# A change to a kernel

A Trainium2 kernel in raw Bass. Each change is traced through the code before it is run; then its result is given, and at the end why.

## The inputs

From the reference program:

~~~python
kernel_name = 'mk_gps_d2_gnn_r16_e1eab3'
~~~

The reference program's inputs, by name, type and shape:

~~~text
x: float32 [3125, 256]
src: int32 [50000]
dst: int32 [50000]
edge_weight: float32 [50000]
L0_gnn_W1: float32 [256, 256]
L0_gnn_b1: float32 [256]
L0_gnn_W2: float32 [256, 256]
L0_gnn_b2: float32 [256]
L0_mix_w_qkv: float32 [768, 256, 5]
L0_mix_bn_gamma: float32 [768]
L0_mix_bn_beta: float32 [768]
L0_mix_w_dw: float32 [768, 1, 5]
L0_mix_w_pw: float32 [768, 32, 1]
L0_mix_w_res: float32 [256, 512, 1]
L0_mix_b_res: float32 [256]
L0_ffn_Wr: float32 [256, 8]
L0_ffn_br: float32 [8]
L0_ffn_W1: float32 [8, 256, 512]
L0_ffn_b1: float32 [8, 512]
L0_ffn_W2: float32 [8, 512, 256]
L0_ffn_b2: float32 [8, 256]
L0_ffn_gamma: float32 [256]
L0_ffn_beta: float32 [256]
L1_gnn_W1: float32 [256, 1024]
L1_gnn_b1: float32 [1024]
L1_gnn_W2: float32 [1024, 256]
L1_gnn_b2: float32 [256]
L1_mix_kln_weight: float32 [8, 1, 32]
L1_mix_kln_bias: float32 [8, 1, 32]
L1_mix_vln_weight: float32 [8, 1, 32]
L1_mix_vln_bias: float32 [8, 1, 32]
L1_ffn_gate_w: float32 [256, 16]
L1_ffn_gate_b: float32 [16]
L1_ffn_w1: float32 [16, 256, 512]
L1_ffn_b1: float32 [16, 512]
L1_ffn_w2: float32 [16, 512, 256]
L1_ffn_b2: float32 [16, 256]
L1_ffn_gamma: float32 [256]
L1_ffn_beta: float32 [256]
~~~

## The kernel

This version passes the check below. Parts that the changes do not touch are left out, as marked.

~~~python
import math
from contextlib import ExitStack
import numpy as np
import concourse.bass as bass
from concourse import mybir
F32 = mybir.dt.float32
I32 = mybir.dt.int32
U32 = mybir.dt.uint32
BF16 = mybir.dt.bfloat16
ALU = mybir.AluOpType
ACT = mybir.ActivationFunctionType
AX = mybir.AxisListType
ds = bass.ds
P = 128
N = 3125
D = 256
KD = D // P
E = 50000
U = 5
T = -(-N // P)
NP = T * P
NI = T // U
TAIL = N - (T - 1) * P
assert T % U == 0
C = 4
GE = C * P
B = 4
G = -(-E // (GE * B)) * B
GB = G // B
W = 96
MAXR = -(-N // W)
NA = NP + P
BIG = 16384.0
CH = U * P
HALF = CH // 2
NCH = NP // CH
TD = 3 * D
KQ = TD // P
HID1 = 1024
F0, E0 = 512, 8
F1, E1 = 512, 16
TOPK = 2
TILES1 = (TOPK * N + E1 * (P - 1)) // P
PAIRS = -(-TILES1 // 2)
SLOTS = 2 * PAIRS * P
HC = 32
HEADS = D // HC
CAPACITY = float(math.ceil(N * 1.25 / E0))
MAXNORM = float(np.float32(1.0 - 1e-5))
ATANH_MAX = math.atanh(MAXNORM)
TINY = 1e-30
class Asked:
    def __init__(self, engine, asked, answered):
        self.engine, self.asked, self.answered, self.n = engine, asked, answered, 0
    def ask(self, instruction):
        self.n += 1
        instruction.then_inc(self.asked, 1)
        self.engine.wait_ge(self.answered, self.n)
    def take(self):
        self.n += 1
        self.engine.wait_ge(self.asked, self.n)
    def give(self, instruction):
        instruction.then_inc(self.answered, 1)
class Chain:
    def __init__(self, engine, semaphore):
        self.engine, self.semaphore = engine, semaphore
        self.before, self.n, self.base = 0, 0, None
    def __call__(self, instruction):
        instruction.then_inc(self.semaphore, 1)
        self.n += 1
        at = self.before + self.n
        self.engine.wait_ge(self.semaphore, at if self.base is None else self.base + at)
    def enter(self, i, per):
        self.before, self.n, self.per, self.base = self.before + self.n, 0, per, i * per
    def leave(self, times):
        assert self.n == self.per, (self.n, self.per)
        self.before, self.n, self.base = self.before + self.per * times, 0, None
def kernel_body(nc, A, out):
    with ExitStack() as ctx:
        def sb(name, shape, dt=F32):
            return ctx.enter_context(nc.sbuf_tensor(name, shape, dt))
        semaphores = {}
        def S(name):
            if name not in semaphores:
                semaphores[name] = ctx.enter_context(nc.semaphore(name))
            return semaphores[name]
        X = sb("X", [P, T, D])
        big = sb("big", [P, KD * NP + (KD + 1) * NA])
        XNT = big[:, 0:KD * NP].rearrange("p (k n) -> p k n", k=KD)
        ACC = big[:, KD * NP:KD * NP + (KD + 1) * NA].rearrange("p (k n) -> p k n", k=KD + 1)
        MB = sb("MB", [P, T, D])
# ... lines 92 to 97 left out
        before = sb("before", [P, P])
        pcol = sb("pcol", [P, 2])
        tables = sb("tables", [P, 4, (G + 1) * C])
        def table(k):
            return tables[:, k, :].rearrange("p (g c) -> p g c", c=C)
        idx = table(0).bitcast(I32)
# ... lines 104 to 117 left out
        rs = sb("rs", [P, T])
        nm = sb("nm", [P, T])
        sc = sb("sc", [P, 8, T])
        valid = sb("valid", [P, T])
        dinvc = sb("dinvc", [P, T])
        NWORK = 20640
        work = sb("work", [P, NWORK])
        PS = ctx.enter_context(nc.psum_tensor("PS", [P, 8, 512], F32))
        xn_dram = nc.dram_tensor("xn_table", (NP, D), F32).ap()
        xe_dram = nc.dram_tensor("expert_rows", (SLOTS + TOPK * P, D), F32).ap()
        xs_dram = nc.dram_tensor("xs_table", (NP, D), F32).ap()
        def areas(*sizes, start=0):
            at, found = start, []
            for n in sizes:
                found.append(work[:, at:at + n])
                at += n
            assert at <= NWORK, at
            return found
        def v3(ap, b):
            return ap.rearrange("p (a b) -> p a b", b=b)
# ... lines 138 to 141 left out
        GATHER = B * C * D + 3 * C * W
        xb = v3(gflat[:, 0:U * D], D)
# ... lines 144 to 196 left out
        NTILE = 2 * PAIRS
# ... lines 198 to 216 left out
        def stage_end(eng, k):
            eng.drain().then_inc(S("stages"), 1)
            eng.wait_ge(S("stages"), 5 * k)
        def col(ap, t):
            return ap[:, ds(t, 1)]
        def tile_of(ap, t):
            return ap[:, ds(t, 1), :].rearrange("p a b -> p (a b)")
        def row(ap):
            return ap.rearrange("(a n) -> a n", a=1)
        full_groups, last_group = E // GE, E % GE
        def tiles_stats(src, i):
            nc.vector.sem_inc(S("dve_seen"), 1)
            for u in range(U):
                ins = nc.vector.bn_stats(tile_of(st, i * U + u), tile_of(src, i * U + u))
            return ins
        def ln_stats(v, ch, root, eps):
            for t in range(T):
                ins = nc.vector.bn_aggr(mv[:, t, :], st[:, t, :])
            ch(ins)
            root.ask(nc.vector.tensor_scalar(rs[:, :], mv[:, :, 1], eps, None, ALU.add))
            ch(nc.vector.reciprocal(rs[:, :], rs[:, :]))
            ch(nc.vector.scalar_tensor_tensor(out=nm[:, :], in0=mv[:, :, 0], scalar=-1.0, in1=rs[:, :],
                                              op0=ALU.mult, op1=ALU.mult))
        def root_of(fn, ap, scale=1.0):
            fn.take()
            fn.give(nc.scalar.activation(ap, ap, ACT.Sqrt, scale=scale))
        def ln_tiles_dve(v, s, scaled=None, extra=None):
            with v.Fori(0, NI) as i:
                for u in range(U):
                    t = i * U + u
                    v.wait_ge(S(s + "_tp"), t + 1)
                    if s != "l1":
                        v.wait_ge(S(s + "_mb"), t + 1)
                    nc.vector.tensor_scalar(xb[:, u, :], tile_of(X, t), col(rs, t), col(nm, t),
                                            ALU.mult, ALU.add).then_inc(S(s + "_xb"), 1)
                    if scaled is not None:
                        v.wait_ge(S(s + "_xb"), t + 1)
                        nc.vector.tensor_scalar(hb[:, u, :], xb[:, u, :], col(scaled, t), None,
                                                ALU.mult).then_inc(S(s + "_hb"), 1)
                if extra is not None:
                    for u in range(U):
                        extra(i, u, i * U + u)
        def ln_tiles_pe(pe, s, scaled=False, after=None):
            if s == "f0":
                nc.tensor.matmul(PS[:, 7, 0:KD], zeros[:, :], ident[:, 0:KD], start=True, stop=False, skip_group_check=True)
            nc.tensor.sem_inc(S(s + "_tp"), U)
            with pe.Fori(0, NI) as i:
                for u in range(U):
                    t = i * U + u
                    pe.wait_ge(S(s + "_xb"), t + 1)
                    pe.wait_ge(S(s + "_free"), t + 1)
                    for k in range(KD):
                        ins = nc.tensor.transpose(PS[:, u, k * P:(k + 1) * P], xb[:, u, k * P:(k + 1) * P], ident[:, :])
                    if s == "f0":
                        for m in range(KD):
                            ins = nc.tensor.matmul(PS[:, 7, m:m + 1], xb[:, u, m * P:(m + 1) * P], ones[:, 0:1],
                                                   start=False, stop=False, skip_group_check=True)
                    if scaled:
                        pe.wait_ge(S(s + "_hb"), t + 1)
                        for k in range(KD):
                            ins = nc.tensor.transpose(PS[:, u, D + k * P:D + (k + 1) * P],
                                                      hb[:, u, k * P:(k + 1) * P], ident[:, :])
                        for m in range(KD):
                            nc.tensor.matmul(PS[:, 5 + m, 0:D], hb[:, u, m * P:(m + 1) * P], hb[:, u, :],
                                             start=False, stop=False, skip_group_check=True)
                            ins = nc.tensor.matmul(PS[:, 7, m:m + 1], hb[:, u, m * P:(m + 1) * P], ones[:, 0:1],
                                                   start=False, stop=False, skip_group_check=True)
                    ins.then_inc(S(s + "_tp"), 1)
                if after is not None:
                    for u in range(U):
                        after(i, u, i * U + u)
        def ln_tiles_pool(pool, s):
            nc.gpsimd.sem_inc(S(s + "_mb"), U)
            with pool.Fori(0, NI) as i:
                for u in range(U):
                    t = i * U + u
                    pool.wait_ge(S(s + "_xb"), t + 1)
                    pool.sem_inc(S("idxs_seen"), 1)
                    nc.gpsimd.tensor_copy(tile_of(MB, t), xb[:, u, :]).then_inc(S(s + "_mb"), 1)
        def ln_tiles_act(act, s, table=None, scaled=False):
            nc.scalar.sem_inc(S(s + "_free"), U)
            if table is not None:
                nc.scalar.sem_inc(S(s + "_mb"), U)
            with act.Fori(0, NI) as i:
                for u in range(U if table is not None else 0):
                    t = i * U + u
                    nc.scalar.activation(tile_of(MB, t), tile_of(X, t), ACT.Identity, bias=col(table[1], t),
                                         scale=col(table[0], t)).then_inc(S(s + "_mb"), 1)
                for u in range(U):
                    t = i * U + u
                    act.wait_ge(S(s + "_tp"), t + 1 + U)
                    ins = nc.scalar.activation(XNT[:, :, ds(t * P, P)], v3(PS[:, u, 0:D], P), ACT.Copy)
                    if scaled:
                        ins = nc.scalar.activation(H0T[:, :, ds(t * P, P)], v3(PS[:, u, D:2 * D], P), ACT.Copy)
                    ins.then_inc(S(s + "_free"), 1)
        def table_store(sp, s, dram):
            with sp.Fori(0, NI) as i:
                sp.wait_ge(S(s + "_mb"), i * U + 2 * U)
                sp.dma_start(dram.rearrange("(t p) d -> p t d", p=P)[:, ds(i * U, U), :],
                             MB[:, ds(i * U, U), :]).then_inc(S(s + "_table"), 16)
            sp.wait_ge(S(s + "_table"), 16 * NI)
        def gather_pool(pool, s, dram, r, b):
            for q in range(B):
                n = r * G + b * B + q
                nxt = (q + 1) % B
                pool.wait_ge(S(f"{s}_rows{nxt}"), (r * GB + b + (q + 1) // B) * (16 * C))
                nc.gpsimd.tensor_copy(idxs[:, nxt, :], tile_of(idx, b * B + q + 1)).then_inc(S(s + "_idxs"), 1)
                pool.wait_ge(S(s + "_sum"), n + 1)
                pool.wait_ge(S(s + "_idxs"), n + r + 1)
                nc.gpsimd.sem_inc(S("idxs_seen"), 1)
                for j in range(C):
                    nc.gpsimd.indirect_dma_start(
# ... lines 329 to 331 left out
        def first_indices(pool, s, r):
            if not isinstance(r, int):
                pool.wait_ge(S(s + "_idxs"), r * (G + 1))
                pool.sem_inc(S("idxs_seen"), 1)
            nc.gpsimd.tensor_copy(idxs[:, 0, :], tile_of(idx, 0)).then_inc(S(s + "_idxs"), 1)
        def gather_pe(pe, s, r, b, q, degrees):
            n = r * G + b * B + q
# ... lines 339 to 351 left out
        def windows(s, g, h, weighted):
            for j in range(C):
                at = rel[:, ds(g, 1), j:j + 1].rearrange("p a c -> p (a c)")
                wt_j = ewt[:, ds(g, 1), j:j + 1].rearrange("p a c -> p (a c)")
                if weighted:
                    nc.vector.tensor_scalar(oh16[:, h, j, :], iota[:, :], at, None, ALU.is_equal)
                    ins = nc.vector.tensor_scalar(oh[:, h, j, :], iota[:, :], at, wt_j, ALU.is_equal, ALU.mult)
                else:
                    ins = nc.vector.tensor_scalar(oh[:, h, j, :], iota[:, :], at, None, ALU.is_equal)
            ins.then_inc(S(s + "_oh"), 1)
        def gather_dve(v, s, r, b, q, weighted, step=None):
            g = b * B + q
            planes = KD + 1 if weighted else KD
            windows(s, g + 1, (q + 1) % 2, weighted)
            if step:
                step(b, q)
            v.wait_ge(S(s + "_sum"), r * G + g + 1 + B)
            start = v.value_load(base[0:1, ds(g, 1)], min_val=0, max_val=N)
            into = ACC[:, 0:planes, ds(start, W)]
            nc.vector.tensor_tensor(into, into, v3(PS[:, 5 + q % 2, 0:planes * W], W), ALU.add)\
                .then_inc(S(s + "_added"), 1)
            v.wait_ge(S(s + "_added"), r * G + g + 1 + 2)
        def next_round(v, s, r):
            nc.vector.tensor_scalar(rel[:, 0:G, :], rel[:, 0:G, :], -float(W), None, ALU.add)\
                .then_inc(S(s + "_round"), 1)
            nc.vector.tensor_scalar(base[:, :], base[:, :], float(W), float(N), ALU.add, ALU.min)\
                .then_inc(S(s + "_round"), 1)
            v.wait_ge(S(s + "_round"), r * 2 + 2)
        def gather_pool_all(pool, s, dram):
            first_indices(pool, s, 0)
            with pool.Fori(0, GB) as b:
                gather_pool(pool, s, dram, 0, b)
            more = pool.value_load(rounds[0:1, 0:1], min_val=1, max_val=MAXR)
            with pool.If(more > 1):
                with pool.Fori(1, more) as r:
                    first_indices(pool, s, r)
                    with pool.Fori(0, GB) as b:
                        gather_pool(pool, s, dram, r, b)
        def gather_pe_all(pe, s, degrees, step):
            nc.tensor.sem_inc(S(s + "_sum"), B)
            with pe.Fori(0, GB) as b:
                for q in range(B):
                    gather_pe(pe, s, 0, b, q, degrees)
                    step(b, q)
            more = pe.value_load(rounds[0:1, 0:1], min_val=1, max_val=MAXR)
            with pe.If(more > 1):
                with pe.Fori(1, more) as r:
                    with pe.Fori(0, GB) as b:
                        for q in range(B):
                            gather_pe(pe, s, r, b, q, degrees)
# ... lines 402 to 416 left out
        def slot(u):
            return PS[:, u % 4, 0:D]
        def slot_free(t, u):
            return t + 1 + {0: 4, 4: 1}.get(u, 0)
        def bank(u):
            return PS[:, u, 0:D]
        def up_pe(pe, s, c, weights, rhs, at0, units):
            for m, w in enumerate(weights):
                for h in range(2):
                    n = m * 2 + h
                    pe.wait_ge(S(s + "_upfree"), at0 + n + 1)
                    for k in range(KD):
                        ins = nc.tensor.matmul(PS[:, 4 + n % 4, 0:HALF], w[k], rhs(k, c * CH + h * HALF),
                                               start=k == 0, stop=k == KD - 1)
                    ins.then_inc(S(s + "_up"), 1)
        def up_act(act, s, c, units, at0, func, bias, into):
            for m in range(units // 2):
                for h in range(2):
                    n = m * 2 + h
                    act.wait_ge(S(s + "_up"), at0 + n + 1)
                    nc.scalar.activation(into(m)[:, h * HALF:(h + 1) * HALF], PS[:, 4 + n % 4, 0:HALF], func,
                                         bias=bias(m)).then_inc(S(s + "_upfree"), 1)
        def root_act(act, base, i):
            act.wait_ge(S("ln_var"), base + i + 1)
            nc.scalar.activation(rs5[:, :], rs5[:, :], ACT.Sqrt).then_inc(S("ln_root"), 1)
        def epilogue_act(act, base, i):
            root_act(act, base, i)
            act.wait_ge(S("ln_scale"), base + i + 1)
            act.sem_inc(S("act_seen"), 1)
            for u in range(U):
                ins = nc.scalar.activation(tile_of(MB, i * U + u), tile_of(MB, i * U + u), ACT.Identity,
                                           bias=nm5[:, u:u + 1], scale=rs5[:, u:u + 1])
            ins.then_inc(S("mbn"), 1)
# ... lines 450 to 474 left out
        EPILOGUE = 6
        @block.sync
        def _(sp):
            def load(dst, src, name):
                sp.dma_start(dst, src).then_inc(S(name), 16)
# ... lines 480 to 553 left out
            with sp.Fori(0, NI - 1) as i:
                sp.wait_ge(S("x_final"), i + 1)
                sp.dma_start(out[0:(T - U) * P, :].rearrange("(t p) d -> p t d", p=P)[:, ds(i * U, U), :],
                             X[:, ds(i * U, U), :]).then_inc(S("out"), 16)
            sp.wait_ge(S("x_final"), NI)
            sp.dma_start(out[(T - U) * P:(T - 1) * P, :].rearrange("(t p) d -> p t d", p=P),
                         X[:, T - U:T - 1, :]).then_inc(S("out"), 16)
            sp.dma_start(out[(T - 1) * P:N, :], X[0:TAIL, T - 1, :]).then_inc(S("out"), 16)
            sp.wait_ge(S("out"), 16 * (NI + 1))
        @block.gpsimd
        def _(pool):
# ... lines 565 to 594 left out
            nc.gpsimd.memset(idx[:, G, :], 0).then_inc(S("consts"), 1)
            nc.gpsimd.memset(ACC[:, :, :], 0.0).then_inc(S("consts"), 1)
            nc.gpsimd.memset(H0T[:, :, NP:NP + P], 0.0).then_inc(S("consts"), 1)
            stage_end(pool, 1)
            ln_tiles_pool(pool, "l0")
            stage_end(pool, 2)
            gather_pool_all(pool, "g0", xn_dram)
            stage_end(pool, 3)
            stage_end(pool, 4)
            ln_tiles_pool(pool, "f0")
            nc.gpsimd.memset(ACC[:, 0:KD, :], 0.0)
            pool.wait_ge(S("w_f0n"), 32)
            pool.wait_ge(S("f0_xb"), T)
            with pool.Fori(0, NI) as i:
                xx = X[:, ds(i * U, U), :]
                nc.gpsimd.tensor_tensor(xx, xx, gb0[:, 1:2, :].to_broadcast((P, U, D)), ALU.add)\
                    .then_inc(S("x_beta"), 1)
            stage_end(pool, 5)
            stage_end(pool, 6)
            gather_pool_all(pool, "g1", xs_dram)
            stage_end(pool, 7)
            stage_end(pool, 8)
            ln_tiles_pool(pool, "f1")
            stage_end(pool, 9)
            pool.wait_ge(S("f1_slots"), 1)
            pool.wait_ge(S("slots_zero"), 16 * KD)
            for t in range(T):
                if t >= U:
                    pool.wait_ge(S(f"f1_rows{t % U}"), t // U * 16 * TOPK)
                for k in range(TOPK):
                    nc.gpsimd.indirect_dma_start(
                        out=xe_dram, out_offset=bass.IndirectOffsetOnAxis(ap=slots[:, k, t:t + 1], axis=0),
                        in_=MB[:, t, :], in_offset=None).then_inc(S(f"f1_rows{t % U}"), 16)
            for u in range(U):
                pool.wait_ge(S(f"f1_rows{u}"), NI * 16 * TOPK)
            nc.gpsimd.sem_inc(S("f1_scattered"), 1)
            nc.gpsimd.sem_inc(S("f1_ys_free"), 2)
            with pool.Fori(0, PAIRS) as i:
                for k in range(2):
                    pool.wait_ge(S("f1_ys"), i * 2 + k + 1 + 2)
                    pool.sem_inc(S("idxs_seen"), 1)
                    nc.gpsimd.dma_start(xe_dram[ds((i * 2 + k) * P, P), :], ys[:, k, :]).then_inc(S(f"f1_out{k}"), 16)
                for k in range(2):
# ... lines 638 to 640 left out
            for k in range(2):
                pool.wait_ge(S(f"f1_out{k}"), PAIRS * 16)
            with pool.Fori(0, NI) as i:
                for u in range(U):
                    t = i * U + u
# ... lines 646 to 648 left out
                    pool.wait_ge(S("f1_idxs"), t + 1)
                    pool.sem_inc(S("idxs_seen"), 1)
                    for k in range(TOPK):
                        nc.gpsimd.indirect_dma_start(
# ... lines 653 to 656 left out
        def _(act):
# ... lines 658 to 664 left out
            ln_tiles_act(act, "l0", scaled=True)
# ... lines 666 to 669 left out
            def mixer_relu(t):
                act.wait_ge(S("mix_conv"), t + 1)
                act.wait_ge(S("mix_hh"), t + 1)
                for j in range(KQ):
                    nc.scalar.activation(hh[:, 2 + j, :], PS[:, j // 4, (j % 4) * P:(j % 4 + 1) * P], ACT.Relu,
                                         bias=bnt[:, j:j + 1], scale=bns[:, j:j + 1]).then_inc(S("mix_h"), 1)
                act.wait_ge(S("mix_h"), t * KQ + KQ)
                nc.scalar.activation(hsq, hh[:, 2:8, :], ACT.Square)
            mixer_relu(0)
            nc.scalar.sem_inc(S("mix_read"), 1)
            with act.Fori(0, T) as t:
# ... lines 681 to 686 left out
                act.wait_ge(S("mix_f"), t + 1)
                nc.scalar.activation(ff[:, 2, :], ff[:, 0, :], ACT.Sqrt, scale=1e-30).then_inc(S("mix_eps"), 1)
                act.wait_ge(S("mix_o"), t + 1 + 1)
                nc.scalar.activation(osq_, oo_, ACT.Square).then_inc(S("mix_osq"), 1)
                mixer_relu(t + 1)
                act.wait_ge(S("mix_ft"), t + 1 + 1)
                act.sem_inc(S("act_seen"), 1)
                nc.scalar.activation(tile_of(MB, t), PS[:, 7, D:2 * D], ACT.Copy)
                nc.scalar.activation(sc[:, 0:2, ds(t, 1)].rearrange("p k a -> p (k a)"), PS[:, 7, 0:2], ACT.Copy)\
                    .then_inc(S("mix_read"), 1)
            stage_end(act, 3)
            root_of(fn, sc[:, 0, :])
            with act.Fori(0, NI) as i:
                for u in range(U):
                    t = i * U + u
                    act.wait_ge(S("m0_ft"), t + 1)
                    nc.scalar.activation(ust_[:, 0:D], tile_of(MB, t), ACT.Square, accum_out=col(sc[:, 1, :], t))\
                        .then_inc(S("m0_sq"), 1)
                    act.wait_ge(S("m0_sq"), t + 1)
# ... lines 706 to 709 left out
            act.wait_ge(S("m0_done"), 1)
            with act.Fori(0, NI) as i:
                for u in range(U):
                    t = i * U + u
# ... lines 714 to 716 left out
                for u in range(U):
                    t = i * U + u
                    act.wait_ge(S("n0_y"), t + 1)
                    nc.scalar.activation(hb[:, u, :], tile_of(MB, t), ACT.Square,
                                         accum_out=col(sc[:, 1, :], t)).then_inc(S("n0_ss"), 1)
            root_of(fn, sc[:, 1, :])
            stage_end(act, 4)
            root_of(fn, rs[:, :])
            ln_tiles_act(act, "f0")
            for k in range(TOPK + 1):
                fn.take()
                n = E0 if k < 2 else 1
                fn.give(nc.scalar.activation(r0[0:1, 2, 0:n], r0[0:1, 1, 0:n], ACT.Exp))
            nc.scalar.sem_inc(S("f0_upfree"), 4)
            act.wait_ge(S("w_f0"), 16 * 8)
            def f0_up(c):
                act.wait_ge(S("f0_dn"), c * U + U)
                for e in range(TOPK):
                    up_act(act, "f0", c, 8, c * 16 + 8 * e, ACT.Gelu,
                           lambda m: f0b1_[:, 4 * e + m:4 * e + m + 1], lambda m: f0h[:, e, m, :])
            f0_up(0)
            with act.Fori(1, NCH) as c:
                f0_up(c)
                epilogue_act(act, 0, c - 1)
            epilogue_act(act, 0, NCH - 1)
            stage_end(act, 5)
            root_of(fn, dinvc[:, :])
            root_of(fn, rs[:, :])
            act.wait_ge(S("l1_norms"), 1)
            ln_tiles_act(act, "l1", table=(sc[:, 0, :], sc[:, 1, :]))
            stage_end(act, 6)
            for c in range(-(-T // 4)):
                act.wait_ge(S("dinv_mm"), c + 1)
                n = min(4 * P, NP - c * 4 * P)
                nc.scalar.activation(ACC[:, KD, c * 4 * P:c * 4 * P + n], PS[:, 3 + c % 2, 0:n], ACT.Copy)\
                    .then_inc(S("dinv_row"), 1)
            with act.Fori(0, T) as t:
                act.wait_ge(S("m1_c"), t + 1)
                nc.scalar.activation(csq, zb, ACT.Square).then_inc(S("m1_sq"), 1)
                act.wait_ge(S("m1_ss"), t + 1)
                nc.scalar.activation(hst[:, 2, :], hst[:, 1, :], ACT.Sqrt, scale=1.0 / (HC - 1))\
                    .then_inc(S("m1_std"), 1)
            stage_end(act, 7)
# ... lines 760 to 764 left out
            stage_end(act, 8)
            root_of(fn, rs[:, :])
            ln_tiles_act(act, "f1")
            fn.take()
            fn.give(nc.scalar.activation(sc[:, 1, :], sc[:, 0, :], ACT.Exp))
            stage_end(act, 9)
            act.wait_ge(S("f1_scattered"), 1)
            def copy_xt(n, k):
                act.wait_ge(S("f1_tx"), n + 1 + 2)
                nc.scalar.activation(xt[:, k, :, :], v3(PS[:, k, 0:D], P), ACT.Copy).then_inc(S("f1_xt"), 1)
            for k in range(2):
                copy_xt(k, k)
            with act.Fori(0, PAIRS) as i:
                for k in range(2):
                    act.wait_ge(S("f1_h"), i * 2 + k + 1)
                    act.wait_ge(S("f1_y"), i * 2 + k + 1)
                    for m in range(4):
                        ins = nc.scalar.activation(ht[:, k, m, :], PS[:, 2 + k, m * P:(m + 1) * P], ACT.Relu,
                                                   bias=b1s[:, k, m:m + 1])
                    ins.then_inc(S("f1_ht"), 1)
                for k in range(2):
                    copy_xt(i * 2 + 2 + k, k)
            stage_end(act, 10)
            with act.Fori(0, NI) as i:
                epilogue_act(act, NCH, i)
        @block.tensor
        def _(pe):
# ... lines 792 to 800 left out
            stage_end(pe, 1)
            for m in range(KD):
                nc.tensor.matmul(PS[:, 5 + m, 0:P], zeros[:, :], ident[:, :], start=True, stop=False, skip_group_check=True)
                nc.tensor.matmul(PS[:, 5 + m, P:D], zeros[:, :], ident[:, :], start=False, stop=False, skip_group_check=True)
            nc.tensor.matmul(PS[:, 7, 0:KD], zeros[:, :], ident[:, 0:KD], start=True, stop=False, skip_group_check=True)
            ln_tiles_pe(pe, "l0", scaled=True)
            for m in range(KD):
                nc.tensor.matmul(PS[:, 5 + m, 0:P], zeros[:, :], ident[:, :], start=False, stop=True, skip_group_check=True)
            nc.tensor.matmul(PS[:, 7, 0:KD], zeros[:, :], ident[:, 0:KD], start=False, stop=True,
                             skip_group_check=True).then_inc(S("gram"), 1)
            pe.wait_ge(S("w_conv"), 16 * 3)
            pe.wait_ge(S("gram_sb"), 2)
            pe.wait_ge(S("l0_free"), T + U)
            for m in range(KD):
                for h in range(2):
                    for k in range(KD):
                        ins = nc.tensor.matmul(PS[:, 2 * m + h, 0:TD // 2], gram[:, k, m * P:(m + 1) * P],
                                               wc[:, k, h * (TD // 2):(h + 1) * (TD // 2)], start=k == 0, stop=k == KD - 1)
            ins.then_inc(S("bn_cw"), 1)
            for j in range(KQ):
                for k in range(KD):
                    nc.tensor.matmul(PS[:, 7, 8 + j:9 + j], wc[:, k, j * P:(j + 1) * P], sc[:, 7, k:k + 1],
                                     start=k == 0, stop=k == KD - 1)
            pe.wait_ge(S("bn_zz"), 1)
            for j in range(KQ):
# ... lines 826 to 830 left out
            def mixer_conv(t):
                for j in range(KQ):
                    for k in range(KD):
                        ins = nc.tensor.matmul(PS[:, j // 4, (j % 4) * P:(j % 4 + 1) * P],
                                               wc[:, k, j * P:(j + 1) * P], H0T[:, k, ds(t * P, P)],
                                               start=k == 0, stop=k == KD - 1)
                ins.then_inc(S("mix_conv"), 1)
# ... lines 838 to 888 left out
            ln_tiles_pe(pe, "f0")
# ... lines 890 to 916 left out
            ln_tiles_pe(pe, "l1")
# ... lines 918 to 930 left out
            def mixer1_pe(t, q):
                if q == 3:
                    pe.wait_ge(S("m1_z"), t + 1)
                    for m in range(KD):
                        nc.tensor.matmul(PS[:, 0, m * P:(m + 1) * P], zb[:, m * P:(m + 1) * P], zb[:, m * P:(m + 1) * P],
                                         start=False, stop=False, skip_group_check=True)
                        nc.tensor.matmul(PS[:, 2, m:m + 1], zb[:, m * P:(m + 1) * P], ones[:, 0:1],
                                         start=False, stop=False, skip_group_check=True)
                    nc.tensor.matmul(PS[:, 1, 0:D], ones[:, :], zb[:, 0:D],
                                     start=False, stop=False, skip_group_check=True).then_inc(S("m1_mm"), 1)
# ... lines 941 to 965 left out
            def gate_pe(i, u, t):
                pe.wait_ge(S("f1_stg"), t + 1)
                ins = nc.tensor.matmul(PS[:, u, D:D + E1], ones[0:1, :], grow_[0:1, :], start=True, stop=False)
                for k in range(KD):
                    ins = nc.tensor.matmul(PS[:, u, D:D + E1], stg2[:, u, k, :], gate[:, k, :],
                                           start=False, stop=k == KD - 1)
                ins.then_inc(S("f1_gate"), 1)
            ln_tiles_pe(pe, "f1", after=gate_pe)
# ... lines 974 to 979 left out
            def transpose_x(n, k):
                pe.wait_ge(S(f"f1_xs{k}"), 16 + (n - k) * 8)
                for m in range(KD):
                    ins = nc.tensor.transpose(PS[:, k, m * P:(m + 1) * P], xs[:, k, m * P:(m + 1) * P], ident[:, :])
                ins.then_inc(S("f1_tx"), 1)
# ... lines 985 to 1014 left out
        def _(v):
# ... lines 1016 to 1028 left out
            v.wait_ge(S("consts"), 18)
            for q, table in enumerate((idx[:, 0:G, :], rel0[:, :, :], ewt[:, 0:G, :])):
                ch(nc.vector.tensor_copy(table.rearrange("p g c -> p c g"), v3(PS[:, q, :], P)[:, :, 0:G]))
            ch(nc.vector.tensor_copy(rel[:, 0:G, :], rel0[:, :, :]))
            ch(nc.vector.tensor_copy(base0[:, :], PS[0:1, 3, 0:G]))
# ... lines 1034 to 1036 left out
            v.wait_ge(S("x_in"), 32)
            with v.Fori(0, NI) as i:
                ch.enter(i, 1)
                ch(tiles_stats(X, i))
            ch.leave(NI)
            ln_stats(v, ch, fn, 1e-5)
            n2, n, lo, hi, ln, fac = (sc[:, k, :] for k in range(6))
            ch(nc.vector.tensor_tensor(n2, rs[:, :], rs[:, :], ALU.mult))
            ch(nc.vector.tensor_tensor(n2, n2, mv[:, :, 1], ALU.mult))
            fn.ask(nc.vector.tensor_scalar(n2, n2, float(D), TINY, ALU.mult, ALU.max))
            ch(nc.vector.tensor_scalar(lo, n, MAXNORM, None, ALU.min))
            ch(nc.vector.tensor_scalar(hi, lo, 1.0, None, ALU.add))
            ch(nc.vector.tensor_scalar(lo, lo, -1.0, 1.0, ALU.mult, ALU.add))
            ch(nc.vector.reciprocal(lo, lo))
            fn.ask(nc.vector.tensor_tensor(hi, hi, lo, ALU.mult))
            ch(nc.vector.reciprocal(lo, n))
            ch(nc.vector.scalar_tensor_tensor(out=fac, in0=ln, scalar=0.5, in1=lo, op0=ALU.mult, op1=ALU.mult))
            ch(nc.vector.tensor_scalar(lo, n2, 1.0 / 7, 1.0 / 5, ALU.mult, ALU.add))
            ch(nc.vector.tensor_tensor(lo, lo, n2, ALU.mult))
            ch(nc.vector.tensor_scalar(lo, lo, 1.0 / 3, None, ALU.add))
            ch(nc.vector.tensor_tensor(lo, lo, n2, ALU.mult))
            ch(nc.vector.scalar_tensor_tensor(out=lo, in0=lo, scalar=1.0, in1=fac, op0=ALU.add, op1=ALU.subtract))
            ch(nc.vector.scalar_tensor_tensor(out=lo, in0=n, scalar=0.05, in1=lo, op0=ALU.is_lt, op1=ALU.mult))
            ch(nc.vector.tensor_tensor(fac, fac, lo, ALU.add))
            stage_end(v, 1)
            ln_tiles_dve(v, "l0", scaled=fac)
            v.wait_ge(S("gram"), 1)
            nc.vector.tensor_scalar(sc[:, 7, 0:KD], PS[:, 7, 0:KD], 1.0 / N, None, ALU.mult).then_inc(S("gram_sb"), 1)
            v.wait_ge(S("bn_cw"), 1)
            v.wait_ge(S("w_conv"), 48)
            for m in range(KD):
                ch(nc.vector.tensor_tensor(zz[:, m, :].rearrange("p (h o) -> p h o", h=2),
                                           wc[:, m, :].rearrange("p (h o) -> p h o", h=2),
                                           PS[:, 2 * m:2 * m + 2, 0:TD // 2], ALU.mult))
            v.sem_inc(S("bn_zz"), 1)
            v.wait_ge(S("bn_sums"), 1)
            ch(nc.vector.tensor_copy(bnm, PS[:, 7, 8:8 + KQ]))
# ... lines 1074 to 1114 left out
            ch(nc.vector.scalar_tensor_tensor(out=a, in0=a, scalar=ATANH_MAX, in1=b, op0=ALU.mult, op1=ALU.min))
            with v.Fori(0, NI) as i:
                for u in range(U):
                    t = i * U + u
                    nc.vector.scalar_tensor_tensor(out=tile_of(MB, t), in0=tile_of(MB, t), scalar=col(a, t), in1=bres_,
                                                   op0=ALU.mult, op1=ALU.add).then_inc(S("m0_ft"), 1)
            v.wait_ge(S("m0_sq"), T)
            fn.ask(nc.vector.tensor_scalar(b, b, TINY, None, ALU.max))
            ch(nc.vector.reciprocal(f, c4))
            ch(nc.vector.scalar_tensor_tensor(out=f, in0=th, scalar=MAXNORM, in1=f, op0=ALU.min, op1=ALU.mult))
            with v.Fori(0, NI) as i:
                for u in range(U):
                    t = i * U + u
                    ins = nc.vector.scalar_tensor_tensor(out=tile_of(X, t), in0=tile_of(MB, t), scalar=col(f, t),
                                                         in1=tile_of(X, t), op0=ALU.mult, op1=ALU.add)
                ch.enter(i, 1)
                ch(ins)
            ch.leave(NI)
            v.sem_inc(S("m0_done"), 1)
            v.wait_ge(S("w_g0"), 64)
            nc.vector.tensor_tensor(brow_[0:1, 2 * D:3 * D], brow_[0:1, 0:D], brow_[0:1, D:2 * D], ALU.add)\
                .then_inc(S("n0_brow"), 1)
            nc.vector.sem_inc(S("n0_ps"), U)
            with v.Fori(0, NI) as i:
                for u in range(U):
                    t = i * U + u
# ... lines 1141 to 1144 left out
                for u in range(U):
                    t = i * U + u
                    v.wait_ge(S("n0_mm"), t + 1 + U)
                    nc.vector.tensor_copy(tile_of(MB, t), bank(u)).then_inc(S("n0_ps"), 1)
                    v.wait_ge(S("n0_ps"), t + 1 + U)
                    nc.vector.scalar_tensor_tensor(out=tile_of(MB, t), in0=tile_of(MB, t), scalar=0.2,
                                                   in1=tile_of(MB, t), op0=ALU.mult, op1=ALU.max).then_inc(S("n0_y"), 1)
            v.wait_ge(S("n0_ss"), T)
            fn.ask(nc.vector.tensor_scalar(b, b, 1e-24, None, ALU.max))
            ch(nc.vector.reciprocal(b, b))
            with v.Fori(0, NI) as i:
                for u in range(U):
                    t = i * U + u
                    ins = nc.vector.scalar_tensor_tensor(out=tile_of(X, t), in0=tile_of(MB, t), scalar=col(b, t),
                                                         in1=tile_of(X, t), op0=ALU.mult, op1=ALU.add)
                ch.enter(i, 2)
                ch(ins)
                ch(tiles_stats(X, i))
            ch.leave(NI)
            stage_end(v, 4)
            ln_stats(v, ch, fn, 1e-5)
            ln_tiles_dve(v, "f0")
            v.wait_ge(S("route_mm"), 1)
            nc.vector.tensor_scalar(ysum, PS[:, 7, 0:KD], 1.0 / N, None, ALU.mult).then_inc(S("f0_ysum"), 1)
            v.wait_ge(S("route_mm"), 2)
            v.wait_ge(S("w_router"), 32)
            R = lambda k, n=E0: r0[0:1, k, 0:n]
            ch(nc.vector.tensor_tensor(R(3), R(0), PS[0:1, 5, 0:E0], ALU.add))
            for k in range(2):
                ch(nc.vector.tensor_reduce(out=R(5, 1), in_=R(3), axis=AX.X, op=ALU.max))
                fn.ask(nc.vector.tensor_scalar(R(1), R(3), R(5, 1), None, ALU.subtract))
                ch(nc.vector.tensor_reduce(out=R(5, 1), in_=R(2), axis=AX.X, op=ALU.add))
                ch(nc.vector.reciprocal(R(5, 1), R(5, 1)))
                ch(nc.vector.tensor_scalar(R(4), R(2), R(5, 1), None, ALU.mult))
# ... lines 1179 to 1188 left out
            ch(nc.vector.tensor_tensor(r0[0:1, 8, 1:2], r0[0:1, 8, 0:1], R(2, 1), ALU.mult))
            v.sem_inc(S("routed"), 1)
            v.wait_ge(S("route_mm"), 3)
            ch(nc.vector.tensor_copy(wexp, PS[:, 3, 0:TOPK]))
            v.wait_ge(S("w_f0"), 16 * 8)
            for e in range(TOPK):
                ch(nc.vector.tensor_scalar(f0w2[:, e, :, :], f0w2[:, e, :, :], wexp[:, e:e + 1], None, ALU.mult))
            ch(nc.vector.tensor_scalar(f0row_[0:1, 2 * D:3 * D], f0row_[0:1, 0:D], wexp[0:1, 0:1], None, ALU.mult))
            ch(nc.vector.scalar_tensor_tensor(out=f0row_[0:1, 2 * D:3 * D], in0=f0row_[0:1, D:2 * D],
                                              scalar=wexp[0:1, 1:2], in1=f0row_[0:1, 2 * D:3 * D],
                                              op0=ALU.mult, op1=ALU.add))
            v.sem_inc(S("f0_w2s"), 1)
            v.wait_ge(S("f0_mb"), T + U)
            diag = v3(gflat[:, 0:NP], P)
            eye = ident[:, :].rearrange("p (a n) -> p a n", a=1).to_broadcast((P, T, P))
            ch(nc.vector.tensor_tensor(diag, v3(ACC[:, KD, 0:NP], P), eye, ALU.mult))
            ch(nc.vector.tensor_reduce(out=dinvc[:, :], in_=diag, axis=AX.X, op=ALU.add))
            nc.vector.sem_inc(S("f0_dfree"), U)
            v.wait_ge(S("w_f0n"), 32)
            v.wait_ge(S("x_beta"), NI)
            with v.Fori(0, NCH) as c:
                for u in range(U):
                    t = c * U + u
                    v.wait_ge(S("f0_dn"), t + 1 + U)
                    nc.vector.tensor_tensor(tile_of(MB, t), tile_of(MB, t), slot(u), ALU.add)\
                        .then_inc(S("f0_dfree"), 1)
                v.wait_ge(S("f0_dfree"), c * U + 2 * U)
                ch.enter(c, EPILOGUE)
                epilogue_dve(v, ch, 0, c, gb0, False)
            ch.leave(NCH)
            stage_end(v, 5)
            nc.vector.tensor_scalar(rel[:, 0:G, :], rel0[:, :, :], 0.0, None, ALU.add)
            nc.vector.tensor_copy(base[:, :], base0[:, :])
            dinv, some = dinvc[:, :], sc[:, 2, :]
            ch(nc.vector.tensor_scalar(some, dinv, 0.0, None, ALU.is_gt))
            fn.ask(nc.vector.tensor_scalar(dinv, dinv, 1e-12, None, ALU.max))
            ch(nc.vector.reciprocal(dinv, dinv))
            ch(nc.vector.tensor_tensor(dinv, dinv, some, ALU.mult))
            ln_stats(v, ch, fn, 1e-5)
            ch(nc.vector.tensor_tensor(sc[:, 0, :], rs[:, :], dinvc[:, :], ALU.mult))
            ch(nc.vector.tensor_tensor(sc[:, 1, :], nm[:, :], dinvc[:, :], ALU.mult))
            v.sem_inc(S("l1_norms"), 1)
            ln_tiles_dve(v, "l1")
            stage_end(v, 6)
            c1 = Chain(v, S("dve_mix1"))
            def mixer1_dve(t, q):
                z8 = v3(zb, HC)
                if q == 0:
                    c1.enter(t, 3)
                    v.wait_ge(S("m1_mm"), t + 1)
                    c1(nc.vector.tensor_scalar(zb, tile_of(X, t), col(rs, t), col(nm, t), ALU.mult, ALU.add))
                    c1(nc.vector.tensor_reduce(out=hst[:, 0, :], in_=z8, axis=AX.X, op=ALU.add))
                    c1(nc.vector.tensor_scalar(hst[:, 0, :], hst[:, 0, :], 1.0 / HC, None, ALU.mult))
                    mean = hst[:, 0, :].rearrange("p (h a) -> p h a", a=1).to_broadcast((P, HEADS, HC))
# ... lines 1243 to 1247 left out
                elif q == 2:
# ... lines 1249 to 1252 left out
                    v.wait_ge(S("m1_r"), t * 3 + 2)
                    nc.vector.tensor_scalar(hst[:, 3, :], hst[:, 3, :], col(valid, t), None, ALU.mult)\
                        .then_inc(S("m1_r"), 1)
                    v.wait_ge(S("m1_r"), t * 3 + 3)
# ... lines 1257 to 1283 left out
            with v.Fori(0, NCH) as c:
# ... lines 1285 to 1287 left out
                    nc.vector.tensor_copy(stg1[:, u, :, :], XNT[:, :, ds(t * P, P)]).then_inc(S("g1_stg"), 1)
                for u in range(U):
                    t = c * U + u
                    v.wait_ge(S("g1_dn"), t + 1 + U)
                    nc.vector.tensor_tensor(tile_of(X, t), tile_of(X, t), slot(u), ALU.add)\
                        .then_inc(S("g1_dfree"), 1)
                v.wait_ge(S("g1_dfree"), c * U + 2 * U)
                ch.enter(c, 1)
                ch(tiles_stats(X, c))
            ch.leave(NCH)
            stage_end(v, 8)
            ln_stats(v, ch, fn, 1e-5)
            def gate_dve(i, u, t):
                v.wait_ge(S("f1_free"), t + 1 + U)
                v.wait_ge(S("f1_gate"), t + 1)
                nc.vector.tensor_copy(stg2[:, u, :, :], XNT[:, :, ds(t * P, P)]).then_inc(S("f1_stg"), 1)
                v.wait_ge(S("f1_gate"), t + 1 + U)
                nc.vector.tensor_copy(tile_of(lg, t), PS[:, u, D:D + E1]).then_inc(S("f1_lg"), 1)
            ln_tiles_dve(v, "f1", extra=gate_dve)
            v.wait_ge(S("f1_lg"), T)
            for t in range(T):
                ins = nc.vector.max(out=top[:, t, :], in_=lg[:, t, :])
            ch(ins)
            for t in range(T):
                ins = nc.vector.max_index(out=topi[:, t, :], in_max=top[:, t, :], in_values=lg[:, t, :])
            ch(ins)
# ... lines 1314 to 1320 left out
            def by_node(ap):
                return ap.rearrange("p (t a) -> p t a", a=1).to_broadcast((P, T, E1))
            def by_expert(ap, n=T):
                return ap.rearrange("p (a e) -> p a e", a=1).to_broadcast((P, n, E1))
# ... lines 1325 to 1376 left out
            def expert_weights(n, k):
                e = v.value_load(eji[0:1, ds(n, 1)], min_val=0, max_val=E1 - 1)
                nc.vector.tensor_copy(b1s[:, k, :], tile_of(b1t, e))
                nc.vector.tensor_copy(w1s_[:, k * KD * F1:(k + 1) * KD * F1],
                                      e_w1[:, ds(e, 1), :, :].rearrange("p a k f -> p (a k f)")).then_inc(S("f1_w"), 1)
            def pick_bias(n, k):
                nc.vector.tensor_scalar(sel[0:96, k, :], ej_[0:96, ds(n, 1)].to_broadcast((96, P)),
                                        pcol[0:96, 1:2], None, ALU.is_equal).then_inc(S("f1_sel"), 1)
# ... lines 1385 to 1403 left out
            with v.Fori(0, NI) as i:
                for k in range(TOPK):
                    for u in range(U):
                        t = i * U + u
                        if k == 0:
                            v.wait_ge(S(f"f1_rows{u}"), (NI + i + 1) * 16 * TOPK)
                        ins = nc.vector.scalar_tensor_tensor(out=tile_of(MB, t), in0=cmb[:, u, k, :],
                                                             scalar=col((p1, p2)[k], t), in1=tile_of(MB, t),
                                                             op0=ALU.mult, op1=ALU.add)
                        ins.then_inc(S("f1_cmb" if k else "f1_cmb0"), 1)
                    if k == 0:
                        v.wait_ge(S("f1_cmb0"), i * U + U)
# ... lines 1416 to 1419 left out
def kernel(**inputs):
# ... lines 1421 to 1425 left out
    def by_partition(v):
        return np.swapaxes(v.reshape(*v.shape[:-1], -1, P), -1, -2)
# ... lines 1428 to 1444 left out
    dram = {k: nc.dram_tensor(f"in_{k}", v.shape, mybir.dt.from_np(v.dtype), kind="ExternalInput").ap()
            for k, v in laid.items()}
    out = nc.dram_tensor("out_x", (N, D), F32, kind="ExternalOutput").ap()
# ... lines 1448 to 1451 left out
~~~

## The check

Each version is built for the chip and then run in the instruction-level simulator with its race detector on. The run must end, and the outputs must be finite and agree with the reference within bounds. A version can fail by a data race, a semaphore race, a deadlock, NaN or inf, wrong values, a read of memory that it has not written, or a refusal by the build. The simulator fills memory that was never written with NaN and refuses most reads of bytes that still belong to an earlier tile.

## Change 1, to the kernel above

~~~diff
--- before.py
+++ after.py
@@ -31,6 +31,9 @@
 MAXR = -(-N // W)
 NA = NP + P
 BIG = 16384.0
+LN = ("l0", "f0", "l1", "f1")
+COPIES = ("l0", "f0", "f1")
+COPIED = 2
 CH = U * P
 HALF = CH // 2
 NCH = NP // CH
@@ -244,13 +247,13 @@
             with v.Fori(0, NI) as i:
                 for u in range(U):
                     t = i * U + u
-                    v.wait_ge(S(s + "_tp"), t + 1)
-                    if s != "l1":
-                        v.wait_ge(S(s + "_mb"), t + 1)
+                    v.wait_ge(S("ln_tp"), LN.index(s) * (T + U) + t + 1)
+                    if s != "l1" and u < COPIED:
+                        v.wait_ge(S("ln_mb"), COPIES.index(s) * (NI + 1) * COPIED + i * COPIED + u + 1)
                     nc.vector.tensor_scalar(xb[:, u, :], tile_of(X, t), col(rs, t), col(nm, t),
-                                            ALU.mult, ALU.add).then_inc(S(s + "_xb"), 1)
+                                            ALU.mult, ALU.add).then_inc(S("ln_xb"), 1)
                     if scaled is not None:
-                        v.wait_ge(S(s + "_xb"), t + 1)
+                        v.wait_ge(S("ln_xb"), LN.index(s) * T + t + 1)
                         nc.vector.tensor_scalar(hb[:, u, :], xb[:, u, :], col(scaled, t), None,
                                                 ALU.mult).then_inc(S(s + "_hb"), 1)
                 if extra is not None:
@@ -259,12 +262,12 @@
         def ln_tiles_pe(pe, s, scaled=False, after=None):
             if s == "f0":
                 nc.tensor.matmul(PS[:, 7, 0:KD], zeros[:, :], ident[:, 0:KD], start=True, stop=False, skip_group_check=True)
-            nc.tensor.sem_inc(S(s + "_tp"), U)
+            nc.tensor.sem_inc(S("ln_tp"), U)
             with pe.Fori(0, NI) as i:
                 for u in range(U):
                     t = i * U + u
-                    pe.wait_ge(S(s + "_xb"), t + 1)
-                    pe.wait_ge(S(s + "_free"), t + 1)
+                    pe.wait_ge(S("ln_xb"), LN.index(s) * T + t + 1)
+                    pe.wait_ge(S("ln_free"), LN.index(s) * (T + U) + t + 1)
                     for k in range(KD):
                         ins = nc.tensor.transpose(PS[:, u, k * P:(k + 1) * P], xb[:, u, k * P:(k + 1) * P], ident[:, :])
                     if s == "f0":
@@ -281,37 +284,40 @@
                                              start=False, stop=False, skip_group_check=True)
                             ins = nc.tensor.matmul(PS[:, 7, m:m + 1], hb[:, u, m * P:(m + 1) * P], ones[:, 0:1],
                                                    start=False, stop=False, skip_group_check=True)
-                    ins.then_inc(S(s + "_tp"), 1)
+                    ins.then_inc(S("ln_tp"), 1)
                 if after is not None:
                     for u in range(U):
                         after(i, u, i * U + u)
         def ln_tiles_pool(pool, s):
-            nc.gpsimd.sem_inc(S(s + "_mb"), U)
+            nc.gpsimd.sem_inc(S("ln_mb"), COPIED)
             with pool.Fori(0, NI) as i:
-                for u in range(U):
+                for u in range(COPIED):
+                    pool.wait_ge(S("ln_xb"), LN.index(s) * T + i * U + u + 1)
+                    pool.sem_inc(S("idxs_seen"), 1)
+                    nc.gpsimd.tensor_copy(tile_of(MB, i * U + u), xb[:, u, :]).then_inc(S("ln_mb"), 1)
+        def ln_tiles_act(act, s, scaled=False):
+            nc.scalar.sem_inc(S("ln_free"), U)
+            act.wait_ge(S("norms"), ("l0", "f0", "l1", "f1").index(s) + 1)
+            by, plus = (sc[:, 0, :], sc[:, 1, :]) if s == "l1" else (rs, nm)
+            with act.Fori(0, NI) as i:
+                for u in range(0 if s == "l1" else COPIED, U):
                     t = i * U + u
-                    pool.wait_ge(S(s + "_xb"), t + 1)
-                    pool.sem_inc(S("idxs_seen"), 1)
-                    nc.gpsimd.tensor_copy(tile_of(MB, t), xb[:, u, :]).then_inc(S(s + "_mb"), 1)
-        def ln_tiles_act(act, s, table=None, scaled=False):
-            nc.scalar.sem_inc(S(s + "_free"), U)
-            if table is not None:
-                nc.scalar.sem_inc(S(s + "_mb"), U)
-            with act.Fori(0, NI) as i:
-                for u in range(U if table is not None else 0):
+                    nc.scalar.activation(tile_of(MB, t), tile_of(X, t), ACT.Identity, bias=col(plus, t),
+                                         scale=col(by, t)).then_inc(S("ln_mb_act"), 1)
+                for u in range(U):
                     t = i * U + u
-                    nc.scalar.activation(tile_of(MB, t), tile_of(X, t), ACT.Identity, bias=col(table[1], t),
-                                         scale=col(table[0], t)).then_inc(S(s + "_mb"), 1)
-                for u in range(U):
-                    t = i * U + u
-                    act.wait_ge(S(s + "_tp"), t + 1 + U)
+                    act.wait_ge(S("ln_tp"), LN.index(s) * (T + U) + t + 1 + U)
                     ins = nc.scalar.activation(XNT[:, :, ds(t * P, P)], v3(PS[:, u, 0:D], P), ACT.Copy)
                     if scaled:
                         ins = nc.scalar.activation(H0T[:, :, ds(t * P, P)], v3(PS[:, u, D:2 * D], P), ACT.Copy)
-                    ins.then_inc(S(s + "_free"), 1)
+                    ins.then_inc(S("ln_free"), 1)
         def table_store(sp, s, dram):
             with sp.Fori(0, NI) as i:
-                sp.wait_ge(S(s + "_mb"), i * U + 2 * U)
+                if s == "l1":
+                    sp.wait_ge(S("ln_mb_act"), 2 * NI * (U - COPIED) + i * U + U)
+                else:
+                    sp.wait_ge(S("ln_mb_act"), (i + 1) * (U - COPIED))
+                    sp.wait_ge(S("ln_mb"), COPIES.index(s) * (NI + 1) * COPIED + i * COPIED + 2 * COPIED)
                 sp.dma_start(dram.rearrange("(t p) d -> p t d", p=P)[:, ds(i * U, U), :],
                              MB[:, ds(i * U, U), :]).then_inc(S(s + "_table"), 16)
             sp.wait_ge(S(s + "_table"), 16 * NI)
@@ -604,7 +610,8 @@
             ln_tiles_pool(pool, "f0")
             nc.gpsimd.memset(ACC[:, 0:KD, :], 0.0)
             pool.wait_ge(S("w_f0n"), 32)
-            pool.wait_ge(S("f0_xb"), T)
+            pool.wait_ge(S("ln_mb_act"), 2 * NI * (U - COPIED))
+            pool.wait_ge(S("ln_xb"), 2 * T)
             with pool.Fori(0, NI) as i:
                 xx = X[:, ds(i * U, U), :]
                 nc.gpsimd.tensor_tensor(xx, xx, gb0[:, 1:2, :].to_broadcast((P, U, D)), ALU.add)\
@@ -742,8 +749,7 @@
             stage_end(act, 5)
             root_of(fn, dinvc[:, :])
             root_of(fn, rs[:, :])
-            act.wait_ge(S("l1_norms"), 1)
-            ln_tiles_act(act, "l1", table=(sc[:, 0, :], sc[:, 1, :]))
+            ln_tiles_act(act, "l1")
             stage_end(act, 6)
             for c in range(-(-T // 4)):
                 act.wait_ge(S("dinv_mm"), c + 1)
@@ -810,7 +816,7 @@
                              skip_group_check=True).then_inc(S("gram"), 1)
             pe.wait_ge(S("w_conv"), 16 * 3)
             pe.wait_ge(S("gram_sb"), 2)
-            pe.wait_ge(S("l0_free"), T + U)
+            pe.wait_ge(S("ln_free"), T + U)
             for m in range(KD):
                 for h in range(2):
                     for k in range(KD):
@@ -1058,6 +1064,7 @@
             ch(nc.vector.scalar_tensor_tensor(out=lo, in0=lo, scalar=1.0, in1=fac, op0=ALU.add, op1=ALU.subtract))
             ch(nc.vector.scalar_tensor_tensor(out=lo, in0=n, scalar=0.05, in1=lo, op0=ALU.is_lt, op1=ALU.mult))
             ch(nc.vector.tensor_tensor(fac, fac, lo, ALU.add))
+            v.sem_inc(S("norms"), 1)
             stage_end(v, 1)
             ln_tiles_dve(v, "l0", scaled=fac)
             v.wait_ge(S("gram"), 1)
@@ -1163,6 +1170,7 @@
             ch.leave(NI)
             stage_end(v, 4)
             ln_stats(v, ch, fn, 1e-5)
+            v.sem_inc(S("norms"), 1)
             ln_tiles_dve(v, "f0")
             v.wait_ge(S("route_mm"), 1)
             nc.vector.tensor_scalar(ysum, PS[:, 7, 0:KD], 1.0 / N, None, ALU.mult).then_inc(S("f0_ysum"), 1)
@@ -1198,7 +1206,7 @@
                                               scalar=wexp[0:1, 1:2], in1=f0row_[0:1, 2 * D:3 * D],
                                               op0=ALU.mult, op1=ALU.add))
             v.sem_inc(S("f0_w2s"), 1)
-            v.wait_ge(S("f0_mb"), T + U)
+            v.wait_ge(S("ln_mb"), 2 * (NI + 1) * COPIED)
             diag = v3(gflat[:, 0:NP], P)
             eye = ident[:, :].rearrange("p (a n) -> p a n", a=1).to_broadcast((P, T, P))
             ch(nc.vector.tensor_tensor(diag, v3(ACC[:, KD, 0:NP], P), eye, ALU.mult))
@@ -1227,7 +1235,7 @@
             ln_stats(v, ch, fn, 1e-5)
             ch(nc.vector.tensor_tensor(sc[:, 0, :], rs[:, :], dinvc[:, :], ALU.mult))
             ch(nc.vector.tensor_tensor(sc[:, 1, :], nm[:, :], dinvc[:, :], ALU.mult))
-            v.sem_inc(S("l1_norms"), 1)
+            v.sem_inc(S("norms"), 1)
             ln_tiles_dve(v, "l1")
             stage_end(v, 6)
             c1 = Chain(v, S("dve_mix1"))
@@ -1297,8 +1305,9 @@
             ch.leave(NCH)
             stage_end(v, 8)
             ln_stats(v, ch, fn, 1e-5)
+            v.sem_inc(S("norms"), 1)
             def gate_dve(i, u, t):
-                v.wait_ge(S("f1_free"), t + 1 + U)
+                v.wait_ge(S("ln_free"), 3 * (T + U) + t + 1 + U)
                 v.wait_ge(S("f1_gate"), t + 1)
                 nc.vector.tensor_copy(stg2[:, u, :, :], XNT[:, :, ds(t * P, P)]).then_inc(S("f1_stg"), 1)
                 v.wait_ge(S("f1_gate"), t + 1 + U)
~~~

### Trace

1. The diff, in order.
 - Constants `LN`, `COPIES` and `COPIED = 2` are added.
 - `ln_tiles_dve`: waits move to `ln_tp` and `ln_mb`, the latter only for `u < 2`; the increment moves to `ln_xb`.
 - `ln_tiles_pe`: `ln_tp`, `ln_xb`, `ln_free`, with offsets.
 - `ln_tiles_pool`: copies only u = 0, 1 of each trip from `xb` to `MB`.
 - `ln_tiles_act`: waits `norms`, writes `MB` tiles 2..4 (all five for l1) from `X`, counts on `ln_mb_act`, then fills `XNT`.
 - `table_store`: two waits for l0, one for l1.
 - Pool before `x_beta`: waits `ln_mb_act` and `ln_xb`.
 - ACT l1 call, PE `ln_free`, four `norms` increments, DVE `ln_mb` before `diag`, and `ln_free` in `gate_dve`.

2. Constants: N = 3125, T = 25, U = 5, NI = 5. Is each shared semaphore's per-stage total equal to its offset?
 - `ln_xb`: 25 per stage, and only the `xb` instruction increments it, so offsets 0, 25, 50, 75 match `LN.index(s) * T`. The `hb` instruction still counts on its own semaphore.
 - `ln_tp`: `sem_inc` 5 plus 25 is 30, which is `T + U`.
 - `ln_free`: 5 plus 25 is 30.
 - `ln_mb`: 2 plus 5·2 is 12, which is `(NI + 1) * COPIED`; l1 is not in `COPIES` and adds nothing.
 - `ln_mb_act`: l0 15, f0 15, l1 25, f1 15.
 All offsets agree.

3. `ln_tp` by hand, stage f0. PE raises 30 to 35 at entry. DVE at t = 0 waits 31, at t = 4 waits 35, and at t = 5 waits 36, met by tile 0's last transpose or matmul, so `xb[:, 0, :]` has been read. The last is t = 24, wait 55, met by tile 19. ACT waits 30 + t + 1 + 5: 36 at t = 0 and 60 at t = 24. For l1, DVE starts at 61 after a total of 60. No stage can run on a leftover count.

4. `ln_free`: PE in f0 waits 31..55, with 35 from the opening increment; t = 5 waits 36, met by ACT's copy of tile 0 out of bank 0. In `gate_dve`, 3·30 + t + 6 is 96 at t = 0, which is 90 + 5 + one copy, so `XNT` of that tile is written before `stg2` reads it. The PE wait of 30 after l0 is the full l0 total.

5. Could increments of different engines meet one wait? Previously `l1_mb` came from ACT and `l0_mb` from Pool under separate names. Now `ln_mb` is incremented only in `ln_tiles_pool`, `ln_mb_act` only on ACT, `ln_xb` and `norms` only on DVE, `ln_tp` only on PE, `ln_free` only on ACT. Stages are separated by `stage_end`, which increments from a drain and waits for 5·k; the Trainium skill says a drain waits for the engine to go fully idle. So an opening `sem_inc` of a later stage cannot mix with pending increments of the earlier one.

6. Reuse of `xb`. For u = 0, 1, Pool reads it; DVE trip i waits 2i + u + 1 above the offset. Trip 1, u = 0: 3, which is 2 plus Pool's first copy. Trip 4, u = 1: 10, Pool's copy of trip 3. For u = 2..4, does any reader remain without a wait? Pool no longer reads them, ACT reads `X` and not `xb`, and the remaining readers are PE, covered by `ln_tp` (whose increment follows the `hb` work too), and DVE's own `hb`. The removed wait has no reader left to protect. Pool's own wait of offset + 5i + u + 1 names the exact tile written.

7. Operands of the new ACT instruction: `rs`, `nm` (or `sc` rows 0, 1) as [P, 1] fp32 scale and bias, `X` input, `MB` output, all SBUF. The Trainium skill gives ACTIVATE as func(scale·in + bias) with per-partition pointers, the same affine as the DVE's mult and add. Who writes the operands before? `ln_stats` ends with `ch(...)` on `nm`, a completion wait, then `v.sem_inc(S("norms"), 1)`. Values 1, 2, 3, 4 for l0, f0, l1, f1 match `index(s) + 1`; for l1 the increment follows both `sc` products under `ch`. No printed line rewrites `rs` or `nm` before the next barrier: the next `ln_stats` is after `stage_end`.

8. Does anything write `X` while ACT reads it? In f0, Pool adds `gb0` into `X`. It now waits `ln_mb_act` 2·5·3 = 30, which is all of f0's ACT tiles, and `ln_xb` 50, which is all DVE reads. A wait for only one would have left a reader open; both stand before the loop. In l0, l1 and f1 the printed writers of `X` lie in other stages.

9. Does anything touch `MB` too early? In f0, DVE's `tile_of(MB, t) + slot(u)` formerly relied on `f0_mb`. The replacement `ln_mb >= 24` covers only tiles with u < 2. Are ACT's tiles covered? Before the same loop stands `v.wait_ge(S("x_beta"), NI)`; Pool issues those increments after its wait for `ln_mb_act` 30, so ACT's writes are completed before DVE reads. For `diag` over `gflat`, only `xb` readers matter, and 24 is Pool's full count through f0. For f1, the scatter comes after `stage_end` 9, which drains ACT.

10. `table_store`. l0, i = 0: `ln_mb_act` 3 and `ln_mb` 4, i.e. 2 + two copies. i = 4: 15 and 12. l1: 30 + 5i + 5, 35 at first and 55 at the last. The DMA of trip i therefore reads five written tiles. The f0 writes of `MB` follow barriers after that store's own full wait.

11. Cycles? ACT waits `norms` before its loop; DVE raises it after `root_of(fn, rs)` has been answered earlier on ACT, so the request is not stuck behind it. In a trip ACT's `MB` tiles need only `X`, then `ln_tp`. PE needs `ln_xb` and the previous trip's `ln_free`; DVE needs the previous trip's `ln_tp` and Pool's copy. Pool in f0 waits for ACT only after its own copies, and ACT's loop waits for nothing that Pool does after them. For f1, `fn.take()` comes after the loop and DVE asks after its own loop. No cycle closes.

12. Side effects. Pool reaches `memset(ACC[:, 0:KD, :])` sooner in f0; that is still after barrier 4, and the `diag` read uses plane `KD`. No printed wait uses `idxs_seen`, whose count falls. Old names such as `f0_free` might stand in left-out PE lines; they are not printed, and printed order already exists through ACT's Exp answers, issued after its `XNT` copies. No printed line still waits on a retired name.

13. Forecast: the riskiest new access is DVE updating `MB` in f0 tiles that ACT now writes; it is closed by `pool.wait_ge(S("ln_mb_act"), 2 * NI * (U - COPIED))` before `x_beta`. Counts, operands and orders hold in every printed place, so a pass is expected. The residue is a left-out wait on an old name.

Verdict before the run: it passes the check (chance of passing: 85 in 100).

### Result

The version passed the check.

## Why change 1 passed

A near version failed with a data race:

~~~text
RaceCondition: Single-core race (core 0)
WRITE(X) without proper synchronization with prior op READ(X) which is Activation instruction #557, but this WRITE is only synchronized with Activation instructions through #556.
Prior Instruction I-1843 : ACT Activation out=[dt.float32@MB_set:R[Activation_tmp_1841][[6400, 128], [1, 256]]] in=[dt.float32@X_set:R[Activation_tmp_1833][[6400, 128], [1, 256]], dt.float32@nm_set:R[Activation_tmp_1837][[25, 128], [1, 1]], dt.float32@rs_set:R[Activation_tmp_1839][[25, 128], [1, 1]], 0] func=ActivationFunctionType.Identity  update:S[ln_mb_act]++1
[cut]
~~~

From that version to this one:

~~~diff
--- before.py
+++ after.py
@@ -611,4 +611,5 @@
             nc.gpsimd.memset(ACC[:, 0:KD, :], 0.0)
             pool.wait_ge(S("w_f0n"), 32)
+            pool.wait_ge(S("ln_mb_act"), 2 * NI * (U - COPIED))
             pool.wait_ge(S("ln_xb"), 2 * T)
             with pool.Fori(0, NI) as i:
~~~

The weakest place is f0. The change makes ACT read `X` directly for tiles u = 2..4 (`tile_of(X, t)` into `tile_of(MB, t)`), while Pool adds `gb0` into the same `X` in that stage. `pool.wait_ge(S("ln_mb_act"), 2 * NI * (U - COPIED))` waits for 30, all of ACT's tiles of l0 and f0, before the `x_beta` loop.

The near version lacks only that line. Its Pool still waits `ln_xb` at 50, which vouches for DVE's reads but not all of ACT's. DVE's tile 24 waits `ln_tp` 55, met by tile 19. PE's tile 19 waits `ln_free` 50, met by ACT's copy of tile 14, the end of ACT's trip 2. ACT's trip 3 reads of `X` are then unordered.

The message agrees: a read of `X` with `nm` and `rs`, updating `ln_mb_act`, is Activation #557, and the write knows ACT only through #556. The write is likely Pool's `tensor_tensor`, and #557 likely trip 3's first `MB` activation; the message names neither.

The earlier kernel had no ACT read of `X` in f0, so `f0_xb` sufficed. The rule, from the code and message: a writer on another engine must be ordered after every reader's completion. Behaviour on a chip is not run.

The trace in hindsight. The forecast was right. Step 8 decided it: it asked who writes `X` while ACT reads, and closed it with both Pool waits, `ln_mb_act` 30 and `ln_xb` 50. Its remark that a wait for only one would leave a reader open is what the near run shows for `ln_mb_act`. Step 13 ranked the `MB` update as riskiest instead; the same line closes that too, through `x_beta`. Step 12 rested on left-out PE lines when it wondered about old names such as `f0_free`; the pass settles that doubt for this run in the simulator.

To carry over. When a copy moves to another engine and reads the original source instead of a staged buffer, check every later writer of that source for a wait or a barrier that covers the new reader's own completion. A wait on the old reader may cover the new one only up to an earlier trip.
